# A change to a kernel

A Trainium2 kernel in raw Bass. Each change is traced through the code before it is run; then its result is given, and at the end why.

## The inputs

From the reference program:

~~~python
kernel_name = 'mk_sandwich_d2_jaxref_r8_8a5b8b'
~~~

The reference program's inputs, by name, type and shape:

~~~text
L0_attn_x: float32 [2, 512, 512]
L0_attn_Win: float32 [64, 512]
L0_attn_bin: float32 [64]
L0_attn_ln1_w: float32 [4, 64]
L0_attn_ln1_b: float32 [4, 64]
L0_attn_phz_re: float32 [4, 64]
L0_attn_phz_im: float32 [4, 64]
L0_attn_lc_re: float32 [4, 64]
L0_attn_lc_im: float32 [4, 64]
L0_attn_sc_lin: float32 [4, 64]
L0_attn_ln2_w: float32 [4, 64]
L0_attn_ln2_b: float32 [4, 64]
L0_attn_W1: float32 [4, 256, 64]
L0_attn_b1: float32 [4, 256]
L0_attn_W2: float32 [4, 64, 256]
L0_attn_b2: float32 [4, 64]
L0_attn_lnl_w: float32 [64]
L0_attn_lnl_b: float32 [64]
L0_attn_Wout: float32 [512, 64]
L0_attn_bout: float32 [512]
L0_ffn_packed_weight: int32 [512, 256]
L0_ffn_block_scales: float32 [512, 32]
L0_ffn_global_scale: float32 [1]
L0_ffn_lora_A: float32 [16, 512]
L0_ffn_lora_B: float32 [512, 16]
L1_attn_in_proj_w: float32 [512, 2048]
L1_attn_conv_w: float32 [1024, 4]
L1_attn_conv_b: float32 [1024]
L1_attn_x_proj_w: float32 [64, 1024]
L1_attn_dt_proj_w: float32 [1024, 32]
L1_attn_dt_bias: float32 [1024]
L1_attn_A_log: float32 [1024, 16]
L1_attn_D_param: float32 [1024]
L1_attn_out_proj_w: float32 [512, 1024]
L1_attn_dt_ln_w: float32 [32]
L1_attn_B_ln_w: float32 [16]
L1_attn_C_ln_w: float32 [16]
L1_ffn_w1: float32 [1792, 512]
L1_ffn_w1_scale: float32 [14, 4]
L1_ffn_w3: float32 [1792, 512]
L1_ffn_w3_scale: float32 [14, 4]
L1_ffn_w2: float32 [512, 1792]
L1_ffn_w2_scale: float32 [4, 14]
~~~

## The kernel

This version passes the check below. Parts that the changes do not touch are left out, as marked.

~~~python
from contextlib import ExitStack
import concourse.bass as bass
from concourse import mybir
F32 = mybir.dt.float32
I32 = mybir.dt.int32
ALU = mybir.AluOpType
ACT = mybir.ActivationFunctionType
AX_X = mybir.AxisListType.X
P = 128
W = 512
TOK = 1024
SEQ = 512
CH = 256
NCHUNK = TOK // CH
TB = CH // P
KT = W // P
DEPTH, DIM, DFF = 4, 64, 256
DIN, NS, RK = 1024, 16, 32
CT = DIN // P
HCT = CT // 2
INTER = 1792
NJ = INTER // P
SLOTS = 3
UNITS = 2 * NS
DRING = 4
BRING = 3
FINE, COARSE = 32, 16
CST = {}
# ... lines 29 to 32 left out
                  ("b1", 8), ("dt_bias", 8), ("D", 8), ("conv_b", 8), ("conv_w", 32), ("A_log", 128)]:
    CST[_name] = (_at, _at + _n)
    _at += _n
NCST = _at
WP = {}
_at = 0
for _name, _n in [("wout", W), ("xp", CT * 64)]:
    WP[_name] = (_at, _at + _n)
    _at += _n
NWP = _at
NLW = DIN
BEFORE = {
    "attn_out": 1.5, "a_norm": 2, "x1": 3, "xn": 4, "turn_xn": 6.4, "ffn0": 7.5, "ffn1": 8.1,
    "f_stats": 9, "x2": 10, "x2n": 11, "turn_x2": 11.5,
    "in0": 12.5, "in1": 13.5, "in2": 15.6, "in3": 16.5,
    "conv0": 15.5, "conv1": 17, "conv2": 18.5, "conv3": 20.5, "x_proj": 21.5, "ms": 22.2, "norm_bc": 23.2,
    "turn_bc": 24.5, "dt0": 25.5, "log0": 25.6, "dt1": 26.5, "dtx0": 27, "log1": 27.1, "skip0": 27.5, "dtx1": 28.2,
    "skip1": 28.5}
AFTER = {
    "z0": 0.5, "silu0": 1, "gate0": 1.1, "z1": 2.5, "silu1": 3.1, "gate1": 3.2, "z2": 4.5, "silu2": 5, "gate2": 5.1,
    "z3": 5.5, "silu3": 7, "gate3": 7.1, "turn_y0": 7.6, "turn_y1": 8.2,
    "out0": 9.1, "out1": 9.6, "out2": 10.1, "out3": 11.1,
    "o_stats": 12, "x3": 13, "x3n": 14, "turn_x3": 15.1}
FIRST_G, PER_BLOCK = 17, 1
TIMES = {}
for _c in range(NCHUNK):
    for _what, _t in BEFORE.items():
        TIMES[_what, _c] = UNITS * (_c - 1) + _t
    for _what, _t in AFTER.items():
        TIMES[_what, _c] = UNITS * (_c + 1) + _t
    if _c == NCHUNK - 1:
        for _i in range(4):
            TIMES[f"z{_i}", _c] = UNITS * _c + 14.5 + _i
            TIMES[f"silu{_i}", _c] = UNITS * _c + 14.6 + _i
    _per = 1 if _c >= NCHUNK - 2 else PER_BLOCK
    for _i in range(NJ):
        _t = UNITS * (_c + 1) + FIRST_G + _per * _i
        TIMES[f"g{_i}", _c] = _t + 0.7
        TIMES[f"h{_i}", _c] = _t + 1 + 0.3
        TIMES[f"w{_i}", _c] = _t + _per + 0.8
    _t += _per + 0.9 if _c >= NCHUNK - 2 else max(_per + 0.9, UNITS * (_c + 2) + 7.2 - _t)
    TIMES["y_done", _c] = _t
    TIMES["y_stats", _c] = _t + 1
    TIMES["result", _c] = _t + 2
for _what, _t in (("hide", 1.6), ("act", 2.1), ("ffn", 2.5), ("cen1", 3.1), ("var1", 4.1)):
    TIMES["last_" + _what, 0] = -UNITS + _t
ROUNDS = range(-1, NCHUNK + 2)
def pieces(k, u):
    now = UNITS * k + u
    return [key for key, t in sorted(TIMES.items(), key=lambda e: e[1]) if now <= t < now + 1]
ROUND0 = [("cen2", "Y"), ("cen1", "X"), ("var2", "Y"), ("var1", "X"), ("sig1", "X"), ("turn", "X"), ("hide", "Y"),
          ("scan", "X"), ("act", "Y"), ("add", "X"), ("ffn", "Y")]
ORDER0 = []
for _r in range(2 * DEPTH + 2):
    for _what, _who in ROUND0:
        _h = _r % 2 if _who == "X" else 1 - _r % 2
        _l = _r // 2 if _who == "X" else (_r - 1) // 2
        if _who == "X" and (_l < DEPTH or _what in ("cen1", "var1")) or _who == "Y" and 0 <= _l < DEPTH:
            ORDER0.append((_what, _l, _h))
_n = ORDER0.index(("hide", DEPTH - 1, 1))
ORDER0, _last = ORDER0[:_n], ORDER0[_n:]
LAST0 = {"last_" + step[0]: step for step in _last}
PAIRS0 = (0, 2, 1, 3)
UNPACK = 32
UNPACK_AT = ("var1", "var2", "sig1", "hide", "act")
LORA_AT = (("sig1", 3, 1), ("hide", 3, 0), ("scan", 3, 1), ("act", 3, 0))
RSTD_OF = {"a_norm": ("r1", 0), "x1": ("r2", 1), "f_stats": ("r3", 2), "x2": ("r4", 3),
           "o_stats": ("p5", 4), "x3": ("p6", 5), "y_stats": ("p7", 6)}
def parts(what):
    name = what.rstrip("0123456789")
    return name, int(what[len(name):] or 0)
SEGS = [(0, RK), (RK, RK + NS), (RK + NS, RK + 2 * NS)]
def build(nc, a, out):
    ctx = ExitStack()
    with ctx:
        def sb(name, shape, dt=F32):
            return ctx.enter_context(nc.sbuf_tensor(name, shape, dt))
        def sem(name):
            return ctx.enter_context(nc.semaphore(name))
        PS = ctx.enter_context(nc.psum_tensor("PS", [P, 8, 512], F32))
        TR = (0, 1)
        MMB = (2, 3)
        GUB = (4, 5)
        YAB = (6, 7)
# ... lines 117 to 121 left out
        XR = sb("XR", [P, TOK // P, W])
        HT = sb("HT", [P, 2, KT, CH])
        XF = sb("XF", [P, KT, CH])
        LR = sb("LR", [P, TB, W])
        LP = sb("LP", [P, TB, W])
# ... lines 127 to 129 left out
        DT = sb("DT", [P, 2, CT, CH])
        DTX = sb("DTX", [P, 2, CT, CH])
        XI = sb("XI", [P, CT, CH + 4])
        XC = sb("XC", [P, CT, CH])
        TH = sb("TH", [P, 2, CH])
        Y = sb("Y", [P, 2, TB, DIN])
        BB = sb("BB", [P, 2, 2, CH])
        DA = sb("DA", [P, DRING, HCT, CH])
        DBX = sb("DBX", [P, BRING, HCT, CH])
        H = sb("H", [P, 2, HCT, CH])
        HC = sb("HC", [P, UNITS, HCT])
        G = sb("G", [P, 2, W])
        GT = sb("GT", [P, 2, CH])
        HJ = sb("HJ", [P, 2, CH])
        SP = sb("SP", [P, TB, 64])
        SPN = sb("SPN", [P, 2, TB, 64])
        DR = sb("DR", [48, CH])
        HN = sb("HN", [P, SEQ])
        BS = sb("BS", [P, 8, TB, 6])
        MV = sb("MV", [P, 8, TB, 2])
        VE = sb("VE", [P, 8, TB])
        RS = sb("RS", [P, 8, TB])
        MS = sb("MS", [P, 3, TB])
        MSR = sb("MSR", [P, 3, TB])
        half = sb("half", [P, 8])
        NA = sb("NA", [P, P])
# ... lines 156 to 159 left out
        COS = Y[:, 0, :, :].rearrange("p a (b t) -> p (a b) t", t=SEQ)
        SIN = Y[:, 1, :, :].rearrange("p a (b t) -> p (a b) t", t=SEQ)
# ... lines 162 to 167 left out
        UR, VI, HB = (wk2[:, i, :] for i in range(3))
# ... lines 169 to 175 left out
        FR = sb("FR", [P, DEPTH, FINE + 1])
        FI = sb("FI", [P, DEPTH, FINE + 1])
        CR = sb("CR", [P, DEPTH, COARSE + 1])
        CI = sb("CI", [P, DEPTH, COARSE + 1])
# ... lines 180 to 183 left out
        def C(name, i=None):
            lo, hi = CST[name]
            return cst[:, lo:hi] if i is None else cst[:, lo + i:lo + i + 1]
# ... lines 187 to 193 left out
        woutT = wp[:, WP["wout"][0]:WP["wout"][1]]
        xpT = wp[:, WP["xp"][0]:WP["xp"][1]].rearrange("p (c e) -> p c e", c=CT)
        la_at = GT[0:16, :, :].rearrange("r a t -> r (a t)")
        loraA = la_at.rearrange("r (k i) -> r k i", k=4)
        loraB = HJ[0:16, :, :].rearrange("r a t -> r (a t)")
        dpT = lw[0:RK, :]
        convw = C("conv_w").rearrange("p (c k) -> p c k", c=CT)
        wsc = nc.dram_tensor("w_scaled", (NJ, P, 1536), F32, kind="Internal").ap()
        b_rows = nc.dram_tensor("b_rows", (NCHUNK, NS, CH), F32, kind="Internal").ap()
        names = """cst_in x_in0 x_in1 x_in2 x_in3 w_in deq_in misc_in
            pw0 pw1 pw2 scaled st0 st1 st2
            unit tables table_in half_set
            ln0_stats ln0_rstd xn0 xn0_turned xt0_copied h_in powers
            h_new0 centred0 squared0 variance0 rstd0 normed0 exped0 clamped0 sigmoid0 hidden_sum0 hidden0 ffn_sum0 hn0
            h_new1 centred1 squared1 variance1 rstd1 normed1 exped1 clamped1 sigmoid1 hidden_sum1 hidden1 ffn_sum1 hn1
            lora_prod weff_ready diag_ready na_ready na_exp
            ld0 ld1 ld2 free0 free1 free2
            attn_out a_read r1_stats r1_rstd xn turned_xn xt
            ffn0_prod ffn0_copied r3_stats r3_rstd x2n turned_x2 ht r2_stats r2_rstd r4_stats r4_rstd
            in_prod in_copied carry tail_kept conv conv_tanh xc
            xp_prod sp ms ms_rstd spn turned_bc dr b_stored
            dt_prod dt_split dt_log dt_ready dtx
            skip_prod skip_copied
            bb0 bb1 dbx decay states state_kept turned_h y_sum
            z_prod z_tanh z_read gated turned_y yt out_prod out_copied
            p5_stats p5_rstd p6_stats p6_rstd x3n turned_x3 xf gu_prod gate_tanh gu_read hj w2_prod y_copied
            p7_stats p7_rstd result stored_out
            dve_step act_step pool_step""".split()
        s = {n: sem(n) for n in names}
        readers = [("xt0_copied", i + 1) for i in range(8)]
        readers += [("weff_ready", i + 1) for i in range(4)]
        for k in ROUNDS:
            for n in range(UNITS):
                for what, c in pieces(k, n):
                    name, i = parts(what)
                    if what == "attn_out":
                        readers += [("a_read", TB * c + tb + 1) for tb in range(TB)]
                    elif name == "z":
                        readers.append(("z_read", 4 * c + i + 1))
                    elif what == "turn_xn":
                        readers += [("xt", TB * c + tb + 1) for tb in range(TB)]
                    elif name == "turn_y":
                        readers += [("yt", 4 * c + 2 * i + h + 1) for h in range(2)]
                    elif name == "ffn":
                        readers.append(("ffn0_copied", TB * c + i + 1))
                    elif name == "out" and i < TB:
                        readers.append(("out_copied", TB * c + i + 1))
                    elif what == "turn_x2":
                        readers += [("ht", TB * c + tb + 1) for tb in range(TB)]
                    elif what == "turn_x3":
                        readers += [("xf", TB * c + tb + 1) for tb in range(TB)]
                    elif name == "in":
                        readers.append(("in_copied", 4 * c + i + 1))
                    elif what == "x_proj":
                        readers.append(("sp", c + 1))
                    elif what == "turn_bc":
                        readers.append(("dr", c + 1))
                    elif what in ("dt0", "dt1"):
                        readers += [("dt_split", 4 * c + 2 * i + m + 1) for m in range(2)]
                    elif name == "skip":
                        readers += [("skip_copied", 4 * c + 2 * i + m + 1) for m in range(2)]
        mm_index = {r: i for i, r in enumerate(readers)}
        def bank(name, value):
            return PS[:, MMB[mm_index[(name, value)] % 2], :]
        stream, last_use = [], {}
        for k in ROUNDS:
            for n in range(UNITS):
                for what, c in pieces(k, n):
# ... lines 262 to 264 left out
                            }.get(name, [])
                    for it in uses:
                        if it not in last_use:
                            stream.append(it)
                        last_use[it] = (k, n)
        item = {it: q for q, it in enumerate(stream)}
        def loaded(kind, c, i):
            q = item[(kind, c, i)]
            return q % SLOTS, s[f"ld{q % SLOTS}"], 16 * (q // SLOTS + 1)
        def freed(kind, c, i):
            q = item[(kind, c, i)]
            return s[f"free{q % SLOTS}"], q // SLOTS + 1
        def gate_of(c, i):
            return gate_last[:, i, :] if c == NCHUNK - 1 else G[:, i % 2, :]
        def turned_in(g):
            k, u = g // UNITS, g % UNITS
            return GUB if u % 2 and u in (range(UNITS) if k == 0 else range(3, FIRST_G - 1)) else TR
        def turned_before(g):
            return next((f for f in range(g - 1, -1, -1) if turned_in(f) == turned_in(g)), None)
        def in_done(c, m):
            return freed("ip", c, m // 2) if m % 2 else (s["in_prod"], 2 * c + m // 2 + 1)
        def z_done(c, i):
            return freed("ip", c, 2 + i // 2) if i % 2 else (s["z_prod"], 2 * c + i // 2 + 1)
        def out_done(c, tb):
            return freed("op", c, 1) if tb else (s["out_prod"], c + 1)
        NB = [PS[:, h, 0:CH] for h in range(2)]
        VB = [PS[:, h, CH:2 * CH] for h in range(2)]
        HID = [PS[:, 4 + 2 * h:6 + 2 * h, :].rearrange("p b (f t) -> p b f t", f=2) for h in range(2)]
        def half_cols(h):
            return slice(h * CH, (h + 1) * CH)
        block = ctx.enter_context(nc.Block())
        @block.sync
        def _(sp):
            sp.dma_start(cst[:, :], a["cst"]).then_inc(s["cst_in"], 16)
            for h in range(2):
                for b in range(2):
                    n = 4 * b + 2 * h
                    sp.dma_start(XR[:, n:n + 2, :], a["x"].rearrange("(n p) v -> p n v", p=P)[:, n:n + 2, :]
                                 ).then_inc(s[f"x_in{2 * b + h}"], 16)
            for dst, n in ((w1_at, "w1"), (w2_at, "w2"), (win_at, "win"), (wp[:, :], "wp")):
                sp.dma_start(dst, a[n]).then_inc(s["w_in"], 16)
            sp.dma_start(packed, a["packed"].rearrange("h p o -> p h o")).then_inc(s["deq_in"], 16)
            for g in range(2):
# ... lines 308 to 310 left out
            for dst, n in ((lw[:, :], "lw"), (la_at, "la"), (loraB, "lb")):
                sp.dma_start(dst, a[n]).then_inc(s["deq_in"], 16)
            sp.dma_start(scb[:, :], a["sc"][None, :].to_broadcast((P, 12 * NJ))).then_inc(s["misc_in"], 16)
            sp.dma_start(boutb[:, :], a["bout"][None, :].to_broadcast((P, W))).then_inc(s["misc_in"], 16)
# ... lines 315 to 325 left out
            def fetch(q):
                kind, c, i = stream[q]
                if q >= SLOTS:
                    sp.wait_ge(*freed(*stream[q - SLOTS]))
                dst = ring[:, q % SLOTS, :]
                src = {"ip": a["ip"], "op": a["op"], "w": wsc}[kind][i]
                if kind == "w":
                    dst = dst[:, 0:1536]
                sp.dma_start(dst, src).then_inc(s[f"ld{q % SLOTS}"], 16)
            def spread_b(c, m):
                g = 8 * c + m
                if m == 0:
                    sp.wait_ge(s["b_stored"], 16 * (c + 1))
                if g >= 2:
                    sp.wait_ge(s["dbx"], 4 * (g - 1))
                sp.dma_start(BB[:, g % 2, :, :], b_rows[c, 2 * m:2 * m + 2, :][None, :, :].to_broadcast((P, 2, CH))
                             ).then_inc(s[f"bb{g % 2}"], 16)
# ... lines 343 to 346 left out
            for k in ROUNDS:
                for u in range(UNITS):
                    if 0 <= k < NCHUNK and u % 4 == 0 and u // 4 + 2 < NS // 2:
                        spread_b(k, u // 4 + 2)
                    for what, c in pieces(k, u):
                        if what == "turn_bc":
                            sp.wait_ge(s["dr"], c + 1)
                            sp.dma_start(b_rows[c], DR[RK:RK + NS, :]).then_inc(s["b_stored"], 16)
                    if u == UNITS - 1 and 0 <= k + 1 < NCHUNK:
                        spread_b(k + 1, 0)
# ... lines 357 to 365 left out
            while q < len(stream):
                fetch(q)
                q += 1
            sp.wait_ge(s["stored_out"], 16 * NCHUNK)
        @block.tensor
        def _(pe):
            def turn(dst, src, srcs=4):
                for i in range(srcs):
                    last = pe.transpose(dst[:, i * P:(i + 1) * P], src(i), ident)
                return last
            def free(name, value):
                i = mm_index[(name, value)]
                if i >= 2:
                    pe.wait_ge(s[readers[i - 2][0]], readers[i - 2][1])
# ... lines 380 to 425 left out
            def scan_turn(g):
                pe.wait_ge(s["states"], g + 1)
                before = turned_before(g)
                if turned_in(g) == GUB and g >= 2 * UNITS:
                    pe.wait_ge(s["hj"], NJ * (g // UNITS - 1))
                for tb in range(TB):
                    if before is not None:
                        pe.wait_ge(s["y_sum"], 2 * before + tb + 1)
                    turn(PS[:, turned_in(g)[tb], :], lambda i: H[:, g % 2, i, tb * P:(tb + 1) * P]
                         ).then_inc(s["turned_h"], 1)
            for k in ROUNDS:
                for u in range(UNITS):
                    if 0 <= k < NCHUNK:
                        scan_turn(UNITS * k + u)
                    for what, c in pieces(k, u):
# ... lines 441 to 444 left out
                        if what == "attn_out":
                            pe.wait_ge(s[f"hn{c % 2}"], 1)
                            for tb in range(TB):
                                free("a_read", TB * c + tb + 1)
                                t0 = (c % 2) * CH + tb * P
                                pe.matmul(bank("a_read", TB * c + tb + 1), HN[64 * b:64 * b + 64, t0:t0 + P],
                                          woutT[64 * b:64 * b + 64, :], start=True, stop=True
                                          ).then_inc(s["attn_out"], 1)
                        elif what == "turn_xn":
                            for tb in range(TB):
                                pe.wait_ge(s["xn"], TB * c + tb + 1)
                                free("xt", TB * c + tb + 1)
                                turn(bank("xt", TB * c + tb + 1),
                                     lambda e: LR[:, tb, 256 * (e // 2) + e % 2:256 * (e // 2) + 256:2]
                                     ).then_inc(s["turned_xn"], 1)
                        elif name == "ffn":
                            pe.wait_ge(s["weff_ready"], 4)
                            pe.wait_ge(s["xt"], TB * c + i + 1)
                            free("ffn0_copied", TB * c + i + 1)
                            for e in range(4):
                                last = pe.matmul(bank("ffn0_copied", TB * c + i + 1),
                                                 HT[:, c % 2, e, i * P:(i + 1) * P], weff[:, e, :],
                                                 start=e == 0, stop=e == 3)
                            last.then_inc(s["ffn0_prod"], 1)
                        elif what == "turn_x2":
                            for tb in range(TB):
                                pe.wait_ge(s["x2n"], TB * c + tb + 1)
                                free("ht", TB * c + tb + 1)
                                turn(bank("ht", TB * c + tb + 1), lambda e: LR[:, tb, e * P:(e + 1) * P]
                                     ).then_inc(s["turned_x2"], 1)
                        elif name == "in":
                            slot, ld, v = loaded("ip", c, i // 2)
                            if i % 2 == 0:
                                pe.wait_ge(ld, v)
                                pe.wait_ge(s["ht"], TB * (c + 1))
                            wi = ring[:, slot, :].rearrange("p (k n) -> p k n", k=KT)
                            free("in_copied", 4 * c + i + 1)
                            dst = bank("in_copied", 4 * c + i + 1)
                            for e in range(2):
                                o = ((2 * i + e) % HCT) * P
                                for kk in range(KT):
                                    last = pe.matmul(dst[:, e * CH:(e + 1) * CH], wi[:, kk, o:o + P],
                                                     HT[:, c % 2, kk, :], start=kk == 0, stop=kk == KT - 1)
                            last.then_inc(in_done(c, i)[0], 1)
                        elif what == "x_proj":
                            pe.wait_ge(s["xc"], 4 * (c + 1))
                            free("sp", c + 1)
                            dst = bank("sp", c + 1)
                            for tb in range(TB):
                                for e in range(CT):
                                    last = pe.matmul(dst[:, 64 * tb:64 * tb + 64], XC[:, e, tb * P:(tb + 1) * P],
                                                     xpT[:, e, :], start=e == 0, stop=e == CT - 1)
                            last.then_inc(s["xp_prod"], 1)
                        elif what == "turn_bc":
                            pe.wait_ge(s["spn"], 6 * (c + 1))
                            free("dr", c + 1)
                            dst = bank("dr", c + 1)
                            for tb in range(TB):
                                last = pe.transpose(dst[0:48, tb * P:(tb + 1) * P], SPN[:, c % 2, tb, 0:48], ident)
                            last.then_inc(s["turned_bc"], 1)
                        elif what in ("dt0", "dt1"):
                            pe.wait_ge(s["dr"], c + 1)
                            for m in (2 * i, 2 * i + 1):
                                free("dt_split", 4 * c + m + 1)
                                dst = bank("dt_split", 4 * c + m + 1)
                                for e in range(2):
                                    o = (2 * m + e) * P
                                    last = pe.matmul(dst[:, e * CH:(e + 1) * CH], dpT[:, o:o + P], DR[0:RK, :],
                                                     start=True, stop=True)
                                last.then_inc(s["dt_prod"], 1)
                        elif name == "skip":
                            pe.wait_ge(s["diag_ready"], 1)
                            for h in range(2):
                                r = 4 * c + 2 * i + h + 1
                                free("skip_copied", r)
                                for e in range(HCT):
                                    last = pe.matmul(bank("skip_copied", r)[:, e * P:(e + 1) * P],
                                                     XC[:, HCT * h + e, i * P:(i + 1) * P],
                                                     diagD[:, HCT * h + e, :], start=True, stop=True)
                                last.then_inc(s["skip_prod"], 1)
                        elif name == "z":
# ... lines 526 to 557 left out
                        elif what == "turn_x3":
                            for tb in range(TB):
                                pe.wait_ge(s["x3n"], TB * c + tb + 1)
                                free("xf", TB * c + tb + 1)
                                turn(bank("xf", TB * c + tb + 1), lambda e: LP[:, tb, e * P:(e + 1) * P]
                                     ).then_inc(s["turned_x3"], 1)
                        elif name == "g":
# ... lines 565 to 570 left out
                            if i < 2 and c < NCHUNK - 1:
                                pe.wait_ge(s["y_sum"], 2 * (UNITS * (c + 1) + FIRST_G - 1))
                            for e in range(2):
                                for kk in range(KT):
# ... lines 575 to 589 left out
        def _(act):
            step = [0]
            def link(ins):
                step[0] += 1
                ins.then_inc(s["act_step"], 1)
                act.wait_ge(s["act_step"], step[0])
# ... lines 596 to 655 left out
            for k in ROUNDS:
                for u in range(UNITS):
# ... lines 658 to 663 left out
                    for what, c in pieces(k, u):
# ... lines 665 to 667 left out
                        elif what == "turn_xn":
                            for tb in range(TB):
# ... lines 670 to 674 left out
                                act.activation(HT[:, c % 2, :, tb * P:(tb + 1) * P],
                                               bank("xt", TB * c + tb + 1).rearrange("p (k t) -> p k t", k=KT),
                                               ACT.Copy).then_inc(s["xt"], 1)
                        elif name == "ffn":
                            act.wait_ge(s["ffn0_prod"], TB * c + i + 1)
                            act.activation(LR[:, i, :], bank("ffn0_copied", TB * c + i + 1), ACT.Copy
                                           ).then_inc(s["ffn0_copied"], 1)
                        elif what == "turn_x2":
                            for tb in range(TB):
                                act.wait_ge(s["turned_x2"], TB * c + tb + 1)
                                act.wait_ge(s["ffn0_prod"], TB * (c + 1))
                                act.activation(HT[:, c % 2, :, tb * P:(tb + 1) * P],
                                               bank("ht", TB * c + tb + 1).rearrange("p (k t) -> p k t", k=KT),
                                               ACT.Copy).then_inc(s["ht"], 1)
                        elif name == "in":
                            act.wait_ge(*in_done(c, i))
                            if i == 0:
                                act.wait_ge(s["carry"], c + 1)
                            act.activation(XI[:, 2 * i:2 * i + 2, 3:3 + CH],
                                           bank("in_copied", 4 * c + i + 1).rearrange("p (e t) -> p e t", e=2),
                                           ACT.Copy).then_inc(s["in_copied"], 1)
                        elif name == "conv":
                            act.wait_ge(s["conv"], 4 * c + i + 1)
                            act.activation(TH[:, :, :], XC[:, 2 * i:2 * i + 2, :], ACT.Tanh, scale=0.5
                                           ).then_inc(s["conv_tanh"], 1)
                        elif what == "x_proj":
                            act.wait_ge(s["xp_prod"], c + 1)
                            act.activation(SP[:, :, :],
                                           bank("sp", c + 1)[:, 0:64 * TB].rearrange("p (b e) -> p b e", b=TB),
                                           ACT.Copy).then_inc(s["sp"], 1)
                        elif what == "turn_bc":
                            act.wait_ge(s["turned_bc"], c + 1)
                            if c:
                                act.wait_ge(s["b_stored"], 16 * c)
                                act.wait_ge(s["dt_prod"], 4 * c)
                            act.activation(DR[:, :], bank("dr", c + 1)[0:48, 0:CH], ACT.Copy).then_inc(s["dr"], 1)
                        elif what in ("dt0", "dt1"):
                            if i == 0:
                                if c >= 2:
                                    act.wait_ge(s["states"], UNITS * (c - 1))
                                act.wait_ge(s["tail_kept"], c + 1)
                            for m in (2 * i, 2 * i + 1):
# ... lines 717 to 725 left out
                        elif name == "log":
                            xi = XI[:, HCT * i:HCT * (i + 1), 3:3 + CH]
                            act.wait_ge(s["dt_split"], 4 * c + 2 * (i + 1))
                            link(act.activation(xi, xi, ACT.Exp, scale=-1.0))
# ... lines 730 to 751 left out
                        elif name == "turn_y":
                            for h in range(2):
# ... lines 754 to 759 left out
                                act.activation(XC[:, HCT * h:HCT * h + HCT, i * P:(i + 1) * P],
                                               bank("yt", r).rearrange("p (k t) -> p k t", k=HCT),
                                               ACT.Copy).then_inc(s["yt"], 1)
                        elif name == "out" and i >= TB:
                            tb = i - TB
# ... lines 765 to 771 left out
                        elif what == "turn_x3":
                            for tb in range(TB):
# ... lines 774 to 776 left out
                                act.activation(XF[:, :, tb * P:(tb + 1) * P],
                                               bank("xf", TB * c + tb + 1).rearrange("p (k t) -> p k t", k=KT),
                                               ACT.Copy).then_inc(s["xf"], 1)
                        elif name == "g":
                            g = NJ * c + i
# ... lines 782 to 786 left out
                        elif what == "y_done":
                            act.wait_ge(*freed("w", c, NJ - 1))
                            act.wait_ge(s["gated"], 4 * min(c + 2, NCHUNK - 1))
                            if c == NCHUNK - 1:
                                act.wait_ge(s["result"], TB * c)
                            for tb in range(TB):
                                act.activation(G[:, tb, :], PS[:, YAB[tb], :], ACT.Copy).then_inc(s["y_copied"], 1)
        @block.gpsimd
        def _(pool):
            step = [0]
            def link(ins):
                step[0] += 1
                ins.then_inc(s["pool_step"], 1)
                pool.wait_ge(s["pool_step"], step[0])
# ... lines 801 to 803 left out
            pool.wait_ge(s["cst_in"], 16)
            def rstd(st, v, dst, src, n, done):
                pool.wait_ge(s[st], v)
                pool.tensor_tensor(dst, src, half[:, 0:n], ALU.pow).then_inc(s[done], 1)
            for i, j in enumerate(PAIRS0):
                rstd("ln0_stats", i + 1, RS[:, j, :], VE[:, j, :], TB, "ln0_rstd")
# ... lines 810 to 834 left out
            def inputs(g):
# ... lines 836 to 842 left out
                if g >= BRING:
                    pool.wait_ge(s["states"], g - BRING + 1)
                pool.tensor_tensor(DBX[:, g % BRING, :, :], DTX[:, k % 2, HCT * h:HCT * h + HCT, :],
                                   BB[:, pair % 2, n % 2, :][:, None, :].to_broadcast((P, HCT, CH)), ALU.mult
                                   ).then_inc(s["dbx"], 1)
            def keep(g):
                pool.wait_ge(s["states"], g + 1)
                pool.tensor_copy(HC[:, g % UNITS, :], H[:, g % 2, :, CH - 1]).then_inc(s["state_kept"], 1)
            for k in ROUNDS:
                for u in range(UNITS):
                    if 0 <= k < NCHUNK:
                        if u == 0:
                            inputs(UNITS * k)
                            inputs(UNITS * k + 1)
                        if u + 2 < UNITS:
                            inputs(UNITS * k + u + 2)
                        keep(UNITS * k + u)
                    for what, c in pieces(k, u):
                        if what in RSTD_OF:
                            kind, i = RSTD_OF[what]
                            rstd(kind + "_stats", c + 1, RS[:, i, :], VE[:, i, :], TB, kind + "_rstd")
                        elif what == "in0":
                            if c:
                                pool.wait_ge(s["dt_ready"], 2 * c)
                            pool.tensor_scalar(XI[:, :, 0:3], cv[:, :, :], 0.0 if c % 2 == 0 else 1.0, None, ALU.mult
                                               ).then_inc(s["carry"], 1)
                        elif what == "x_proj":
                            pool.wait_ge(s["conv"], 4 * (c + 1))
                            pool.tensor_copy(cv[:, :, :], XI[:, :, CH:CH + 3]).then_inc(s["tail_kept"], 1)
                        elif what == "ms":
                            rstd("ms", c + 1, MSR[:, :, :].rearrange("p a b -> p (a b)"),
                                 MS[:, :, :].rearrange("p a b -> p (a b)"), 3 * TB, "ms_rstd")
        @block.vector
        def _(dve):
            step = [0]
            def mark(ins):
                step[0] += 1
                ins.then_inc(s["dve_step"], 1)
            def settle():
                dve.wait_ge(s["dve_step"], step[0])
            def link(ins):
                mark(ins)
                settle()
            def tt(o, x, y, op):
                return dve.tensor_tensor(o, x, y, op)
            def ts(o, x, s1, s2, op0, op1=None):
                return dve.tensor_scalar(o, x, s1, s2, op0) if op1 is None else dve.tensor_scalar(o, x, s1, s2, op0, op1)
            def stt(o, x, sc, y, op0, op1):
                return dve.scalar_tensor_tensor(o, x, sc, y, op0, op1)
            def stats(src, i, eps, done):
                for tb in range(TB):
                    mark(dve.bn_stats(BS[:, i, tb, :], src(tb)))
                settle()
                for tb in range(TB):
                    mark(dve.bn_aggr(MV[:, i, tb, :], BS[:, i, tb, :]))
                settle()
                ts(VE[:, i, :], MV[:, i, :, 1], eps, None, ALU.add).then_inc(s[done], 1)
            def normalise(dst, src, i, tb):
                return ts(dst, src, MV[:, i, tb, 0:1], RS[:, i, tb:tb + 1], ALU.subtract, ALU.mult)
            dve.wait_ge(s["cst_in"], 16)
# ... lines 903 to 906 left out
            link(tt(pz[:, 4, :], pz[:, 2, :], pz[:, 3, :], ALU.add))
            ts(pz[:, 0, :], pz[:, 4, :], 1e-19, None, ALU.max).then_inc(s["unit"], 1)
            mark(ts(pz[:, 5, :], pz[:, 4, :], 1e-19, None, ALU.is_gt))
            mark(ts(pz[:, 6, :], pz[:, 4, :], 1e-19, None, ALU.is_le))
# ... lines 911 to 949 left out
            def powers(R, I, top):
                m = 1
                while m < top:
                    bc = (P, DEPTH, m)
                    cmul((R[:, :, m + 1:2 * m + 1], I[:, :, m + 1:2 * m + 1]),
                         (R[:, :, 1:m + 1], I[:, :, 1:m + 1]),
                         (R[:, :, m:m + 1].to_broadcast(bc), I[:, :, m:m + 1].to_broadcast(bc)), (DEPTH, m))
                    m *= 2
# ... lines 958 to 1064 left out
            def scan(g):
                k, u = g // UNITS, g % UNITS
                dve.wait_ge(s["decay"], g + 1)
                dve.wait_ge(s["dbx"], g + 1)
                if g >= 2:
                    dve.wait_ge(s["turned_h"], 2 * (g - 1))
                    dve.wait_ge(s["state_kept"], g - 1)
                for i in range(HCT):
                    first = HC[:, u, i:i + 1] if k % 2 else 0.0
                    last = dve.tensor_tensor_scan(H[:, g % 2, i, :], DA[:, g % DRING, i, :], DBX[:, g % BRING, i, :],
                                                  first, ALU.mult, ALU.add)
                last.then_inc(s["states"], 1)
            def add_y(g):
                k, u = g // UNITS, g % UNITS
                n, h = u // 2, u % 2
                if u == 0:
                    dve.wait_ge(s["skip_copied"], 4 * (k + 1))
                for tb in range(TB):
                    dve.wait_ge(s["turned_h"], 2 * g + tb + 1)
                    if u >= 2:
                        dve.wait_ge(s["y_sum"], 2 * (g - 2) + tb + 1)
                    y = Y[:, k % 2, tb, 512 * h:512 * h + 512]
                    cn = SPN[:, k % 2, tb, 48 + n:49 + n]
                    stt(y, PS[:, turned_in(g)[tb], :], cn, y, ALU.mult, ALU.add).then_inc(s["y_sum"], 1)
            def norm_and_add(src, i, c, stat):
                for tb in range(TB):
                    mark(normalise(src[:, tb, :], src[:, tb, :], i, tb))
                settle()
                for tb in range(TB):
                    x = XR[:, TB * c + tb, :]
                    mark(tt(x, x, src[:, tb, :], ALU.add))
                settle()
                stats(lambda tb: XR[:, TB * c + tb, :], i + 1, 1e-5, stat)
            for k in ROUNDS:
                for u in range(UNITS):
# ... lines 1100 to 1105 left out
                    for what, c in pieces(k, u):
# ... lines 1107 to 1109 left out
                        elif what == "a_norm":
# ... lines 1111 to 1113 left out
                            for tb in range(TB):
                                dve.wait_ge(s["attn_out"], TB * c + tb + 1)
                                tt(LR[:, tb, :], bank("a_read", TB * c + tb + 1), boutb[:, :], ALU.add
                                   ).then_inc(s["a_read"], 1)
# ... lines 1118 to 1122 left out
                        elif what == "xn":
                            dve.wait_ge(s["r2_rstd"], c + 1)
                            for tb in range(TB):
                                normalise(LR[:, tb, :], XR[:, TB * c + tb, :], 1, tb).then_inc(s["xn"], 1)
                        elif what == "f_stats":
                            dve.wait_ge(s["ffn0_copied"], TB * (c + 1))
# ... lines 1129 to 1132 left out
                        elif what == "x2n":
                            dve.wait_ge(s["r4_rstd"], c + 1)
                            for tb in range(TB):
                                normalise(LR[:, tb, :], XR[:, TB * c + tb, :], 3, tb).then_inc(s["x2n"], 1)
                        elif name == "conv":
                            if i == 0 and c >= 2:
                                dve.wait_ge(*out_done(c - 2, 1))
                            dve.wait_ge(s["in_copied"], 4 * c + i + 1)
                            for tap in range(4):
                                for e in range(2):
                                    ct = 2 * i + e
                                    wt = convw[:, ct, tap:tap + 1]
                                    if tap == 0:
                                        mark(ts(XC[:, ct, :], XI[:, ct, 0:CH], wt, C("conv_b", ct),
                                                ALU.mult, ALU.add))
                                        continue
                                    ins = stt(XC[:, ct, :], XI[:, ct, tap:tap + CH], wt, XC[:, ct, :],
                                              ALU.mult, ALU.add)
                                    if tap < 3 or e == 0:
                                        mark(ins)
                                    else:
                                        ins.then_inc(s["conv"], 1)
                                if tap < 3:
                                    settle()
                            dve.wait_ge(s["conv_tanh"], 4 * c + i + 1)
                            link(stt(TH[:, :, :], TH[:, :, :], 1.0, XC[:, 2 * i:2 * i + 2, :], ALU.add, ALU.mult))
                            ts(XC[:, 2 * i:2 * i + 2, :], TH[:, :, :], 0.5, None, ALU.mult).then_inc(s["xc"], 1)
                            dve.wait_ge(s["xc"], 4 * c + i + 1)
                        elif what == "ms":
                            dve.wait_ge(s["sp"], c + 1)
                            tmp = TH[:, 0, 0:64 * TB].rearrange("p (b e) -> p b e", b=TB)
                            link(tt(tmp, SP[:, :, :], SP[:, :, :], ALU.mult))
                            for e, (lo, hi) in enumerate(SEGS):
                                mark(dve.tensor_reduce(MS[:, e, :], tmp[:, :, lo:hi], AX_X, ALU.add))
                            settle()
                            link(ts(MS[:, 0, :], MS[:, 0, :], 1.0 / RK, 1e-6, ALU.mult, ALU.add))
                            ts(MS[:, 1:3, :], MS[:, 1:3, :], 1.0 / NS, 1e-6, ALU.mult, ALU.add).then_inc(s["ms"], 1)
                        elif what == "norm_bc":
                            dve.wait_ge(s["ms_rstd"], c + 1)
                            for e, (lo, hi) in enumerate(SEGS):
                                for tb in range(TB):
                                    stt(SPN[:, c % 2, tb, lo:hi], SP[:, tb, lo:hi], MSR[:, e, tb:tb + 1],
                                        rmsb[:, lo:hi], ALU.mult, ALU.mult).then_inc(s["spn"], 1)
                        elif name == "dtx":
                            half_ct = slice(HCT * i, HCT * (i + 1))
                            dve.wait_ge(s["dt_log"], 2 * c + i + 1)
                            tt(DT[:, c % 2, half_ct, :], DT[:, c % 2, half_ct, :], XI[:, half_ct, 3:3 + CH], ALU.add
                               ).then_inc(s["dt_ready"], 1)
                            dve.wait_ge(s["dt_ready"], 2 * c + i + 1)
                            tt(DTX[:, c % 2, half_ct, :], DT[:, c % 2, half_ct, :], XC[:, half_ct, :], ALU.mult
                               ).then_inc(s["dtx"], 1)
                        elif name == "silu":
# ... lines 1185 to 1201 left out
                        elif what == "x3n":
                            dve.wait_ge(s["p6_rstd"], c + 1)
                            for tb in range(TB):
                                normalise(LP[:, tb, :], XR[:, TB * c + tb, :], 5, tb).then_inc(s["x3n"], 1)
                        elif name == "h":
                            g = NJ * c + i
# ... lines 1208 to 1225 left out
def kernel(**inputs):
# ... lines 1227 to 1231 left out
    def twice(m):
        m = m.reshape(-1, DIM).T
        return np.concatenate([m, m])
    def tiles(m):
        return m.reshape(CT, P, -1).transpose(1, 0, 2).reshape(P, -1)
    one = np.zeros((P, P), np.float32)
# ... lines 1238 to 1271 left out
    aps = {n: nc.dram_tensor(f"in_{n}", x.shape, mybir.dt.from_np(x.dtype), kind="ExternalInput").ap()
           for n, x in arrays.items()}
    out = nc.dram_tensor("out_0", (TOK, W), F32, kind="ExternalOutput").ap()
# ... lines 1275 to 1278 left out
~~~

## The check

Each version is built for the chip and then run in the instruction-level simulator with its race detector on. The run must end, and the outputs must be finite and agree with the reference within bounds. A version can fail by a data race, a semaphore race, a deadlock, NaN or inf, wrong values, a read of memory that it has not written, or a refusal by the build. The simulator fills memory that was never written with NaN and refuses most reads of bytes that still belong to an earlier tile.

## Change 1, to the kernel above

~~~diff
--- before.py
+++ after.py
@@ -42,21 +42,22 @@
 NWP = _at
 NLW = DIN
 BEFORE = {
-    "attn_out": 1.5, "a_norm": 2, "x1": 3, "xn": 4, "turn_xn": 6.4, "ffn0": 7.5, "ffn1": 8.1,
-    "f_stats": 9, "x2": 10, "x2n": 11, "turn_x2": 11.5,
-    "in0": 12.5, "in1": 13.5, "in2": 15.6, "in3": 16.5,
-    "conv0": 15.5, "conv1": 17, "conv2": 18.5, "conv3": 20.5, "x_proj": 21.5, "ms": 22.2, "norm_bc": 23.2,
-    "turn_bc": 24.5, "dt0": 25.5, "log0": 25.6, "dt1": 26.5, "dtx0": 27, "log1": 27.1, "skip0": 27.5, "dtx1": 28.2,
-    "skip1": 28.5}
+    "attn_out": -2.5, "a_norm": -2, "x1": -1, "xn": 0, "turn_xn": 4.4, "ffn0": 5.5, "ffn1": 6.5,
+    "f_stats": 8, "x2": 9, "x2n": 10, "turn_x2": 11.2,
+    "in0": 12.2, "in1": 13.2, "in2": 14.2, "in3": 15.2,
+    "conv0": 14.5, "conv1": 15.5, "x_proj0": 16.5, "conv2": 17.1, "conv3": 18.6, "x_proj1": 19.6, "ms": 21,
+    "norm_bc": 22, "turn_bc": 22.5, "dt0": 23.5, "log0": 24, "dt1": 24.5, "dtx0": 25.5, "log1": 25.6, "dtx1": 27,
+    "skip0": 26.8, "skip1": 27.5}
+BEFORE_1 = {"attn_out": 0.5, "a_norm": 1, "x1": 2, "xn": 3}
 AFTER = {
-    "z0": 0.5, "silu0": 1, "gate0": 1.1, "z1": 2.5, "silu1": 3.1, "gate1": 3.2, "z2": 4.5, "silu2": 5, "gate2": 5.1,
-    "z3": 5.5, "silu3": 7, "gate3": 7.1, "turn_y0": 7.6, "turn_y1": 8.2,
-    "out0": 9.1, "out1": 9.6, "out2": 10.1, "out3": 11.1,
-    "o_stats": 12, "x3": 13, "x3n": 14, "turn_x3": 15.1}
-FIRST_G, PER_BLOCK = 17, 1
+    "z0": 0.5, "silu0": 1, "gate0": 1.1, "z1": 1.5, "silu1": 2, "gate1": 2.1, "z2": 2.5, "silu2": 3, "gate2": 3.1,
+    "z3": 3.5, "silu3": 4, "gate3": 4.1, "turn_y0": 5.2, "turn_y1": 6.2,
+    "out0": 7.2, "out1": 8.2, "out2": 9.2, "out3": 10.2,
+    "o_stats": 11, "x3": 12, "x3n": 13, "turn_x3": 14.1}
+FIRST_G, PER_BLOCK = 15, 1.1
 TIMES = {}
 for _c in range(NCHUNK):
-    for _what, _t in BEFORE.items():
+    for _what, _t in (BEFORE | BEFORE_1 if _c == 1 else BEFORE).items():
         TIMES[_what, _c] = UNITS * (_c - 1) + _t
     for _what, _t in AFTER.items():
         TIMES[_what, _c] = UNITS * (_c + 1) + _t
@@ -70,13 +71,13 @@
         TIMES[f"g{_i}", _c] = _t + 0.7
         TIMES[f"h{_i}", _c] = _t + 1 + 0.3
         TIMES[f"w{_i}", _c] = _t + _per + 0.8
-    _t += _per + 0.9 if _c >= NCHUNK - 2 else max(_per + 0.9, UNITS * (_c + 2) + 7.2 - _t)
+    _t += _per + 0.9 if _c >= NCHUNK - 2 else max(_per + 0.9, UNITS * (_c + 2) + 4.2 - _t)
     TIMES["y_done", _c] = _t
     TIMES["y_stats", _c] = _t + 1
     TIMES["result", _c] = _t + 2
 for _what, _t in (("hide", 1.6), ("act", 2.1), ("ffn", 2.5), ("cen1", 3.1), ("var1", 4.1)):
-    TIMES["last_" + _what, 0] = -UNITS + _t
-ROUNDS = range(-1, NCHUNK + 2)
+    TIMES["last_" + _what, 0] = -UNITS - 4 + _t
+ROUNDS = range(-2, NCHUNK + 2)
 def pieces(k, u):
     now = UNITS * k + u
     return [key for key, t in sorted(TIMES.items(), key=lambda e: e[1]) if now <= t < now + 1]
@@ -211,7 +212,7 @@
             attn_out a_read r1_stats r1_rstd xn turned_xn xt
             ffn0_prod ffn0_copied r3_stats r3_rstd x2n turned_x2 ht r2_stats r2_rstd r4_stats r4_rstd
             in_prod in_copied carry tail_kept conv conv_tanh xc
-            xp_prod sp ms ms_rstd spn turned_bc dr b_stored
+            xp_prod sp_part sp ms ms_rstd spn turned_bc dr b_stored
             dt_prod dt_split dt_log dt_ready dtx
             skip_prod skip_copied
             bb0 bb1 dbx decay states state_kept turned_h y_sum
@@ -244,7 +245,7 @@
                         readers += [("xf", TB * c + tb + 1) for tb in range(TB)]
                     elif name == "in":
                         readers.append(("in_copied", 4 * c + i + 1))
-                    elif what == "x_proj":
+                    elif what == "x_proj0":
                         readers.append(("sp", c + 1))
                     elif what == "turn_bc":
                         readers.append(("dr", c + 1))
@@ -274,6 +275,8 @@
         def freed(kind, c, i):
             q = item[(kind, c, i)]
             return s[f"free{q % SLOTS}"], q // SLOTS + 1
+        def sp_part(c, h):
+            return bank("sp", c + 1)[:, 128 * h:128 * (h + 1)].rearrange("p (b e) -> p b e", b=TB)
         def gate_of(c, i):
             return gate_last[:, i, :] if c == NCHUNK - 1 else G[:, i % 2, :]
         def turned_in(g):
@@ -486,15 +489,18 @@
                                     last = pe.matmul(dst[:, e * CH:(e + 1) * CH], wi[:, kk, o:o + P],
                                                      HT[:, c % 2, kk, :], start=kk == 0, stop=kk == KT - 1)
                             last.then_inc(in_done(c, i)[0], 1)
-                        elif what == "x_proj":
-                            pe.wait_ge(s["xc"], 4 * (c + 1))
-                            free("sp", c + 1)
+                        elif name == "x_proj":
+                            pe.wait_ge(s["xc"], 4 * c + 2 * (i + 1))
+                            if i == 0:
+                                free("sp", c + 1)
                             dst = bank("sp", c + 1)
                             for tb in range(TB):
-                                for e in range(CT):
-                                    last = pe.matmul(dst[:, 64 * tb:64 * tb + 64], XC[:, e, tb * P:(tb + 1) * P],
-                                                     xpT[:, e, :], start=e == 0, stop=e == CT - 1)
-                            last.then_inc(s["xp_prod"], 1)
+                                for e in range(HCT * i, HCT * (i + 1)):
+                                    o = 64 * (TB * i + tb)
+                                    last = pe.matmul(dst[:, o:o + 64], XC[:, e, tb * P:(tb + 1) * P],
+                                                     xpT[:, e, :], start=e % HCT == 0, stop=e % HCT == HCT - 1)
+                            if i == 1:
+                                last.then_inc(s["xp_prod"], 1)
                         elif what == "turn_bc":
                             pe.wait_ge(s["spn"], 6 * (c + 1))
                             free("dr", c + 1)
@@ -697,11 +703,11 @@
                             act.wait_ge(s["conv"], 4 * c + i + 1)
                             act.activation(TH[:, :, :], XC[:, 2 * i:2 * i + 2, :], ACT.Tanh, scale=0.5
                                            ).then_inc(s["conv_tanh"], 1)
-                        elif what == "x_proj":
+                        elif what == "x_proj1":
                             act.wait_ge(s["xp_prod"], c + 1)
-                            act.activation(SP[:, :, :],
-                                           bank("sp", c + 1)[:, 0:64 * TB].rearrange("p (b e) -> p b e", b=TB),
-                                           ACT.Copy).then_inc(s["sp"], 1)
+                            if c:
+                                act.wait_ge(s["spn"], 6 * c)
+                            act.activation(SP[:, :, :], sp_part(c, 0), ACT.Copy).then_inc(s["sp_part"], 1)
                         elif what == "turn_bc":
                             act.wait_ge(s["turned_bc"], c + 1)
                             if c:
@@ -866,7 +872,7 @@
                                 pool.wait_ge(s["dt_ready"], 2 * c)
                             pool.tensor_scalar(XI[:, :, 0:3], cv[:, :, :], 0.0 if c % 2 == 0 else 1.0, None, ALU.mult
                                                ).then_inc(s["carry"], 1)
-                        elif what == "x_proj":
+                        elif what == "x_proj1":
                             pool.wait_ge(s["conv"], 4 * (c + 1))
                             pool.tensor_copy(cv[:, :, :], XI[:, :, CH:CH + 3]).then_inc(s["tail_kept"], 1)
                         elif what == "ms":
@@ -1159,6 +1165,8 @@
                             ts(XC[:, 2 * i:2 * i + 2, :], TH[:, :, :], 0.5, None, ALU.mult).then_inc(s["xc"], 1)
                             dve.wait_ge(s["xc"], 4 * c + i + 1)
                         elif what == "ms":
+                            dve.wait_ge(s["sp_part"], c + 1)
+                            tt(SP[:, :, :], SP[:, :, :], sp_part(c, 1), ALU.add).then_inc(s["sp"], 1)
                             dve.wait_ge(s["sp"], c + 1)
                             tmp = TH[:, 0, 0:64 * TB].rearrange("p (b e) -> p b e", b=TB)
                             link(tt(tmp, SP[:, :, :], SP[:, :, :], ALU.mult))
~~~

### Trace

1. Hunks in order.
 - BEFORE, BEFORE_1, AFTER, FIRST_G 17→15, PER_BLOCK 1→1.1: new issue times. `x_proj` splits into `x_proj0` and `x_proj1`.
 - y_done offset 7.2→4.2: position of the write of G from banks 6,7.
 - `last_*` times 4 units earlier; ROUNDS now starts at -2.
 - New semaphore `sp_part`; the `sp` reader is listed at `x_proj0`.
 - New helper `sp_part(c, h)`: columns 128h to 128h+128 of the `sp` bank.
 - PE: two half sums over e, 256 columns in all.
 - ACT: copies half 0 into SP, with a new `spn` wait.
 - Pool: the cv copy moves to `x_proj1`.
 - DVE: at `ms`, adds half 1 from PSUM into SP and now increments `sp`.

2. Does round -2 contain what it must? For chunk 0, attn_out is at -34.5, last_hide -34.4, a_norm -34, last_act -33.9, last_ffn -33.5, x1 -33, last_cen1 -32.9, xn -32, last_var1 -31.9. The old values were each exactly 4 larger, so the interleaving is identical. Units run from 29 of round -2 to 0 of round -1, inside the new range. `scan_turn`, `inputs`, `keep` and `spread_b` are all guarded by `0 <= k`, or `0 <= k + 1` at u = 31; k = -2 gives -1 and is skipped.

3. Are the names still dispatched? `parts("x_proj0")` gives ("x_proj", 0). PE tests `name == "x_proj"`; ACT and Pool test `what == "x_proj1"`; readers test `"x_proj0"`. Each fires once per chunk, PE twice. About 140 semaphores exist against the 256 on the core, of which some are reserved.

4. PE half sums. i = 0: e = 0..3, o = 0 and 64; i = 1: e = 4..7, o = 128 and 192. `start=e % HCT == 0` with HCT = 4 begins each group at e = 0 or 4, and stop falls at 3 or 7. Groups run one after another, so a start that clears the bank's written bits finds no open group. The Trainium skill's PSUM page says only bits are cleared, not data, so finished columns survive. 256 columns fit one 512-column bank.

5. Does x_proj0 read XC early? It waits `xc >= 4c+2`; conv0 and conv1 write XC 0..3 and each gives one `xc`. It reads e = 0..3. x_proj1 waits 4c+4, covering 4..7. Conv times 14.5, 15.5, 17.1, 18.6 straddle 16.5 and 19.6 in the right order, so PE waits on work issued no later on the others.

6. Bank conflict in the split bank? ACT reads half 0 after `xp_prod >= c+1`, incremented by the last matmul of i = 1. Matmuls complete in order by the skill's TensorE page, so PE has finished. DVE reads half 1 after `sp_part >= c+1`, which is ACT's completion. The next PE writer of that bank is held by `free` on `sp`, incremented by the DVE add, itself after ACT. The three engines are strictly chained.

7. Does holding the bank from 16.5 to 21 deadlock PE? The readers after `sp` must be found. `in` ends at 15.2, `turn_x3` is 14.1, and g and w use banks 4 to 7. Next comes `dr` at 22.5, which frees the reader before `sp`; the first dt_split frees `sp` at 23.5, after ms at 21. The last chunk's z at 14.5..17.5 falls in round 3, where no chunk 4 has an x_proj. Nothing circular.

8. SP. The ACT write for chunk c waits `spn >= 6*c`, meaning all six norm_bc reads of the previous chunk completed; the squares precede those behind `link`. The DVE add reads after `sp_part`, then `dve.wait_ge(s["sp"], c + 1)` covers its own read-after-write. Operands: SP [P,2,64] in SBUF, half 1 [P,2,64] in PSUM. That is one PSUM input, legal, output fp32 SBUF.

9. cv and XI. The tail copy waits `conv >= 4*(c+1)`; log overwrites XI only after ACT's dt0 waited `tail_kept`. in0's carry waits `dt_ready >= 2c`, and ACT's in0 waits carry. All kept.

10. GUB and FIRST_G. For k ≥ 1, turned_in uses banks 4,5 for odd u in range(3, 14), so the last is 13. g0 and g1 wait `y_sum >= 2*(32(c+1)+14)`, the adds of u = 0..13. That closes exactly. In the other direction, round k ≥ 2 waits `hj >= 14(k-1)`; h13 is at 15+14.3+1.3 = 30.6 of the previous round, earlier than u = 3. For u = 15, bank pair TR follows u = 14 and waits on its y_sum, as u = 16 onward does.

11. g/h/w order with 1.1: g0 15.7, h0 16.3, g1 16.8, w0 16.9, h1 17.4, g2 17.9, w1 18.0. This is the earlier cyclic order, so a two-deep HJ and GT see the same sequence. w13 lands at 31.2, before z0 at 32.5.

12. Ring slots in round 3, where z of chunk 3 now overlaps w of chunk 2. Stream: ip(3,2), w0, ip(3,3), w1, w2, w3. w1 reuses ip(3,2), freed at 15.5 before 16.7; w2 reuses w0, freed 16.8 before 17.7; w3 reuses ip(3,3), freed 17.5 before 18.7. No fetch needs a release that comes later.

13. G. y_done waits `gated >= 4*min(c+2, 3)`. For c = 0 that is 8: gate3 of chunk 1 at round 2 + 4.1, y_done at + 4.2. c = 1 needs 12, gate3 at round 3 + 4.1. Order holds.

14. HT, XC, LR reuse. z3 at 3.5 precedes turn_xn at 4.4, which rewrites the same HT half; the guarding wait lies in lines left out. conv0 waits `out_done(c - 2, 1)`, out3 being at 10.2. LR: a_norm of chunk c+1 at unit 30 follows turn_x2 at 11.2, where a guarding line is also left out, but the order is kept. For c = 1, attn_out at 0.5 stays behind hn1 through `hn{c % 2}`.

15. Tail order dt0, log0, dt1, dtx0, log1, skip0, dtx1, skip1 is unchanged (23.5, 24, 24.5, 25.5, 25.6, 26.8, 27, 27.5). xn at u = 0 of the next round waits `r2_rstd`, which Pool issues at x1 in unit 31, before the new round's inputs.

16. Weighing: no printed line fails. The riskiest new access is the DVE read of half 1 beside ACT's read of half 0; `dve.wait_ge(s["sp_part"], c + 1)` closes it. Residual risk is in left-out waits under the new schedule. A pass is expected.

Verdict before the run: it passes the check (chance of passing: 79 in 100).

### Result

The version passed the check.

## Why change 1 passed

A near version was refused by the build:

~~~text
AssertionError: tensor_tensor: in0 and in1 cannot both be in PSUM; an instruction reads at most one non-scalar input from PSUM (copy one to SBUF first)
  line 1277, in kernel: build(nc, aps, out)
  line 874, in build: @block.vector
  line 1163, in _: tt(SP[:, :, :], sums[:, 0, :, :], sums[:, 1, :, :], ALU.add).then_inc(s["sp"], 1)
  line 886, in tt: return dve.tensor_tensor(o, x, y, op)
~~~

From that version to this one:

~~~diff
--- before.py
+++ after.py
@@ -213,5 +213,5 @@
             ffn0_prod ffn0_copied r3_stats r3_rstd x2n turned_x2 ht r2_stats r2_rstd r4_stats r4_rstd
             in_prod in_copied carry tail_kept conv conv_tanh xc
-            xp_prod sp ms ms_rstd spn turned_bc dr b_stored
+            xp_prod sp_part sp ms ms_rstd spn turned_bc dr b_stored
             dt_prod dt_split dt_log dt_ready dtx
             skip_prod skip_copied
@@ -276,4 +276,6 @@
             q = item[(kind, c, i)]
             return s[f"free{q % SLOTS}"], q // SLOTS + 1
+        def sp_part(c, h):
+            return bank("sp", c + 1)[:, 128 * h:128 * (h + 1)].rearrange("p (b e) -> p b e", b=TB)
         def gate_of(c, i):
             return gate_last[:, i, :] if c == NCHUNK - 1 else G[:, i % 2, :]
@@ -702,4 +704,9 @@
                             act.activation(TH[:, :, :], XC[:, 2 * i:2 * i + 2, :], ACT.Tanh, scale=0.5
                                            ).then_inc(s["conv_tanh"], 1)
+                        elif what == "x_proj1":
+                            act.wait_ge(s["xp_prod"], c + 1)
+                            if c:
+                                act.wait_ge(s["spn"], 6 * c)
+                            act.activation(SP[:, :, :], sp_part(c, 0), ACT.Copy).then_inc(s["sp_part"], 1)
                         elif what == "turn_bc":
                             act.wait_ge(s["turned_bc"], c + 1)
@@ -1159,7 +1166,6 @@
                             dve.wait_ge(s["xc"], 4 * c + i + 1)
                         elif what == "ms":
-                            dve.wait_ge(s["xp_prod"], c + 1)
-                            sums = bank("sp", c + 1)[:, 0:256].rearrange("p (h b e) -> p h b e", h=2, b=TB)
-                            tt(SP[:, :, :], sums[:, 0, :, :], sums[:, 1, :, :], ALU.add).then_inc(s["sp"], 1)
+                            dve.wait_ge(s["sp_part"], c + 1)
+                            tt(SP[:, :, :], SP[:, :, :], sp_part(c, 1), ALU.add).then_inc(s["sp"], 1)
                             dve.wait_ge(s["sp"], c + 1)
                             tmp = TH[:, 0, 0:64 * TB].rearrange("p (b e) -> p b e", b=TB)
~~~

The riskiest place is the joining of the two x_proj half sums, which lie in one PSUM bank. `tt(SP[:, :, :], SP[:, :, :], sp_part(c, 1), ALU.add)` has one PSUM input: ACT has already copied half 0 into SBUF, and `dve.wait_ge(s["sp_part"], c + 1)` makes DVE wait for that copy.

The near version had no ACT copy. Its DVE line took `sums[:, 0, :, :]` and `sums[:, 1, :, :]`, both views of the `sp` bank, and the build refused it: "in0 and in1 cannot both be in PSUM". The message states the rule. The Trainium skill's PSUM page adds that trn2 reads a second PSUM input as zeros without an error, so on a chip that version would likely have lost half of each sum (not run).

The other additions hold too. `sp_part` also keeps ACT and DVE from reading the bank at once. `if c: act.wait_ge(s["spn"], 6 * c)` keeps ACT from overwriting SP before the previous chunk's six norm_bc reads finish. `sp` is incremented by the DVE add, so PE reuses the bank only after both reads. The four start groups, one per half and token block, run one after the other in different columns.

The trace in hindsight. The forecast was right. Step 8 decided it: "That is one PSUM input, legal", the very point on which the near version was refused; step 6 closed the bank order. Recounted and right: 140 semaphores, g0 waiting for the adds of u = 0 to 13, h13 at 30.6, w13 at 31.2, and y_done needing `gated` 8 for c = 0 and 12 for c = 1. Step 12's ring order rests on the left-out `uses` table, and step 14's HT and LR guards on left-out waits. For this check the pass settles both doubts; how the schedule behaves on a chip is not run.

To carry over. When a sum is split into two PSUM halves that VectorE must join, check that at most one tensor input of the joining instruction is in PSUM. Then check that the copy of the other half is waited for before the join, and that the bank is released only after the join.
